# A change to a kernel

A Trainium2 kernel in raw Bass. Each change is traced through the code before it is run; then its result is given, and at the end why.

## The inputs

From the reference program:

~~~python
kernel_name = 'mk_adaln_d1_jaxref_r8_1dbc68'
~~~

The reference program's inputs, by name, type and shape:

~~~text
L0_attn_x: float32 [8, 256, 128]
L0_attn_W_qkv: float32 [384, 128]
L0_attn_W_o: float32 [128, 128]
L0_ffn_gate_weight: float32 [8, 128]
L0_ffn_e_score_correction_bias: float32 [8]
L0_ffn_gate_proj: float32 [8, 64, 128]
L0_ffn_up_proj: float32 [8, 64, 128]
L0_ffn_down_proj: float32 [8, 128, 64]
L0_c: float32 [8, 128]
L0_wmod: float32 [128, 768]
~~~

## The kernel

This version passes the check below. Parts that the changes do not touch are left out, as marked.

~~~python
from contextlib import ExitStack
import numpy as np
import concourse.bass as bass
from concourse import mybir
ALU = mybir.AluOpType
ACT = mybir.ActivationFunctionType
AX = mybir.AxisListType
F32 = mybir.dt.float32
F32R = mybir.dt.float32r
BF16 = mybir.dt.bfloat16
B, S, D = 8, 256, 128
H, DH = 16, 8
# ... lines 13 to 29 left out
E, I = 8, 64
NT = S // 128
EI = E * I
# ... lines 33 to 38 left out
BANK = 512
COMPARE_STEPS = 4 + 2 + 1 + 1
ROUTE = COMPARE_STEPS + 1 + 4
GPAD, EPAD = NG - 1, E - 1
# ... lines 43 to 74 left out
def view(ap, dims):
    return bass.AP(ap.tensor, ap.offset, [list(ap.ap[0])] + [list(d) for d in dims])
def program(nc, x, wqkv, wo, gate_w, bias, w_gu, w_down, c_t, wmod, consts, v_spill, out):
    with ExitStack() as ctx:
        def sb(name, shape, dt=F32):
            return ctx.enter_context(nc.sbuf_tensor(name, shape, dt))
        def sem(name):
            return ctx.enter_context(nc.semaphore(name))
        con = sb("con", [128, C_END])
        wqkv_sb, wo_sb = sb("wqkv_sb", [128, 3, D]), sb("wo_sb", [128, D])
        gw_sb = sb("gw_sb", [128, E])
        bias_sb = sb("bias_sb", [128, NT, E])
# ... lines 87 to 92 left out
        gsign, gabs, gsize = (sb(n, [128, 2, B]) for n in ("gsign", "gabs", "gsize"))
        gates = sb("gates", [128, 2, B])
        gate_row = sb("gate_row", [128, B, 2, D])
        rep_bf = sb("rep_bf", [128, 128], BF16)
# ... lines 97 to 102 stand in the diff
        xn1 = sb("xn1", [128, NT, D])
        h_t = sb("h_t", [128, S])
        q_sb = sb("q_sb", [128, S])
        k_bd = sb("k_bd", [128, NKB, G, KB])
# ... lines 107 to 116 left out
        x1 = sb("x1", [128, 2, NT, D])
        stats2, mv2 = sb("stats2", [128, NT, 6]), sb("mv2", [128, NT, 2])
        veps2, rstd2, negm2, shift2 = (sb(n, [128, NT]) for n in ("veps2", "rstd2", "negm2", "shift2"))
        xn2 = sb("xn2", [128, NT, D])
# ... lines 121 to 123 left out
        ex = sb("ex", [128, NT, E])
        exp1, score, choice = (sb(n, [128, NT, E]) for n in ("exp1", "score", "choice"))
        gsum = sb("gsum", [128, NT, NG + 2 * GPAD])
        allowed = sb("allowed", [128, NT, E + 2 * EPAD])
        gbeat, ebeat = sb("gbeat", [128, NT, NG, 2 * GPAD]), sb("ebeat", [128, NT, E, 2 * EPAD])
        grank = sb("grank", [128, NT, NG])
        rank, wsel, cw = (sb(n, [128, NT, E]) for n in ("rank", "wsel", "cw"))
        wsum, wsum2, rsum = (sb(n, [128, NT]) for n in ("wsum", "wsum2", "rsum"))
        tanh_g, gate_a = sb("tanh_g", [128, EI]), sb("gate_a", [128, EI])
        act, act_w = sb("act", [128, NT, EI]), sb("act_w", [128, NT, EI])
# ... lines 134 to 136 left out
        ps = ctx.enter_context(nc.psum_tensor("ps", [128, 8, BANK], F32))
        OB, W0, W1, W2 = 4, 5, 6, 7
        c_loaded, mod1_loaded, mod_loaded, consts_loaded, qkv_loaded, w_loaded = (
            sem("c_loaded"), sem("mod1_loaded"), sem("mod_loaded"), sem("consts_loaded"), sem("qkv_loaded"),
            sem("w_loaded"))
        mod1_ready = sem("mod1_ready")
# ... lines 143 to 148 stand in the diff
        out_stored, last_ready, last_actw_ready = sem("out_stored"), sem("last_ready"), sem("last_actw_ready")
        xt_ps, k_ps, qv_ps = sem("xt_ps"), sem("k_ps"), sem("qv_ps")
        scores_ps, shifted_ps, pv_ps = sem("scores_ps"), sem("shifted_ps"), sem("pv_ps")
        ot_ps, ont_ps, wo_ps = sem("ot_ps"), sem("ont_ps"), sem("wo_ps")
        h2t_ps, logits_ps, up_ps, actt_ps, down_ps = (
            sem("h2t_ps"), sem("logits_ps"), sem("up_ps"), sem("actt_ps"), sem("down_ps"))
        ln1_stat, ln1_var, xn1_ready = sem("ln1_stat"), sem("ln1_var"), sem("xn1_ready")
        blkmax_ready, rowmax_ready, shift_ready = sem("blkmax_ready"), sem("rowmax_ready"), sem("shift_ready")
        rden_ready, on_ready, x1_ready, ln2_stat, ln2_var, xn2_ready = (
            sem("rden_ready"), sem("on_ready"), sem("x1_ready"), sem("ln2_stat"), sem("ln2_var"), sem("xn2_ready"))
        route_step, cw_ready, gate_a_ready, act_ready, yg_ready = (
            sem("route_step"), sem("cw_ready"), sem("gate_a_ready"), sem("act_ready"), sem("yg_ready"))
        h_ready, q_ready, k_ready, probs_ready, o_ready, ont_ready = (
            sem("h_ready"), sem("q_ready"), sem("k_ready"), sem("probs_ready"), sem("o_ready"), sem("ont_ready"))
        v_kept, v_spilled, v_ready, h2_hi_ready = sem("v_kept"), sem("v_spilled"), sem("v_ready"), sem("h2_hi_ready")
        h2_ready, ex_ready, tanh_ready, actt_ready = (
            sem("h2_ready"), sem("ex_ready"), sem("tanh_ready"), sem("actt_ready"))
        eps1_step, rstd1_step, shift1_ready, eps2_step, rstd2_step, shift2_ready = (
            sem("eps1_step"), sem("rstd1_step"), sem("shift1_ready"), sem("eps2_step"), sem("rstd2_step"),
            sem("shift2_ready"))
        h2_lo_ready, wog_ready, actw_ready, out_ready = (
            sem("h2_lo_ready"), sem("wog_ready"), sem("actw_ready"), sem("out_ready"))
        def wait(eng, s, b, per, k):
            v = b * per + k
            if isinstance(v, int) and v <= 0:
# ... lines 174 to 180 stand in the diff
            return {(B - 2, 1): (0, 1), (B - 1, 0): (2, 3), (B - 1, 1): (0, 1)}.get((b, t), (W0, W1))
        def down_bank(b, t):
            return {B - 2: OB, B - 1: 2 + t}.get(b, W1)
        block = ctx.enter_context(nc.Block())
        @block.sync
        def _(sp):
            def load_x(b):
                wait(sp, x1_ready, b - XBUF, 1, 1)
                sp.dma_start(x_sb[:, b % XBUF], x[b].rearrange("(t p) d -> p t d", p=128)).then_inc(x_loaded[b % XBUF], 16)
            def store(b, tiles):
                src = out_sb if b < B - 1 else out_last
                sp.dma_start(out[b].rearrange("(t p) d -> p t d", p=128)[:, tiles], src[:, tiles])\
                  .then_inc(out_stored, 16)
            def place_values(b):
                wait(sp, v_kept, b, 1, 1)
                sp.dma_start(v_spill[b % VB].rearrange("g (t p) d -> p (g t) d", p=128),
                             v_sb[:].rearrange("p g t d -> p (g t) d")).then_inc(v_spilled, 16)
                wait(sp, v_spilled, b, 16, 16)
                wait(sp, pv_ps, b - VB, PARTS, PARTS)
                for g in range(G):
                    sp.dma_start(v_bd[g * KB:(g + 1) * KB, b % VB, :, :, g * DH:(g + 1) * DH]
# ... lines 202 to 204 left out
            def step(i, pre, tail, ffn):
# ... lines 206 to 209 left out
                if ffn:
                    wait(sp, out_ready, i - 2, 1, 1)
                    store(i - 2, slice(0, NT))
            load_x(0)
            sp.dma_start(wm_sb[:, 0:2 * D], wmod[:, 0:2 * D]).then_inc(mod1_loaded, 16)
            sp.dma_start(con[:], consts).then_inc(consts_loaded, 16)
            sp.dma_start(wqkv_sb[:], wqkv).then_inc(qkv_loaded, 16)
            sp.dma_start(wm_sb[:, 2 * D:], wmod[:, 2 * D:]).then_inc(mod_loaded, 16)
            load_x(1)
            for dst, src in ((wo_sb, wo), (gw_sb, gate_w), (bias_sb, bias), (wgu_sb, w_gu), (wd_sb, w_down)):
                sp.dma_start(dst[:], src).then_inc(w_loaded, 16)
            load_x(2)
# ... lines 222 to 227 stand in the diff
                sp.wait_ge(last_ready, t + 1)
                store(B - 1, slice(t, t + 1))
            sp.wait_ge(out_stored, 16 * (B - 1 + NT))
        @block.gpsimd
        def _(pool):
            def norm_scale(b, var, mv, veps, negm, step_done, rs, rs_done, used, sh, ready):
# ... lines 234 to 236 left out
                nc.gpsimd.tensor_scalar(negm[:], mv[:, :, 0], -1.0, None, ALU.mult).then_inc(step_done, 1)
# ... lines 238 to 241 left out
                nc.gpsimd.tensor_tensor(sh[:], negm[:], rs[:], ALU.mult).then_inc(ready, 1)
            def scale_x(b):
                norm_scale(b, ln1_var, mv1, veps1, negm1, eps1_step, rstd1, rstd1_step, xn1_ready, shift1, shift1_ready)
            def scale_wo(i):
                if i == 0:
                    pool.wait_ge(w_loaded, 5 * 16)
                pool.wait_ge(gate_row_ready, min(i // 2 + 1, 4))
                wait(pool, wo_ps, i, 1, 0)
                nc.gpsimd.tensor_tensor(wo_g[:], wo_sb[:], gate_row[:, i, 0, :], ALU.mult).then_inc(wog_ready, 1)
            def weigh_experts(b, t):
                wait(pool, cw_ready, b, 1, 1)
                wait(pool, act_ready, b, NT, t + 1)
                wait(pool, actt_ps, b, NT, 0)
                nc.gpsimd.tensor_tensor(
                    act_w[:, t, :].rearrange("p (e i) -> p e i", e=E),
                    act[:, t, :].rearrange("p (e i) -> p e i", e=E),
                    view(cw[:, t, :], [[1, E], [0, I]]), ALU.mult).then_inc(actw_ready, 1)
            def scale_x1(i):
                norm_scale(i, ln2_var, mv2, veps2, negm2, eps2_step, rstd2, rstd2_step, xn2_ready, shift2, shift2_ready)
            def low_part(i):
                wait(pool, h2_hi_ready, i, 1, 1)
                wait(pool, up_ps, i, NT, 0)
                nc.gpsimd.tensor_tensor(h2_lo[:], h2_t[:], h2_hi[:].bitcast(F32), ALU.subtract)\
                  .then_inc(h2_lo_ready, 1)
            def add_output(b):
# ... lines 267 to 272 stand in the diff
                if tail:
                    scale_x1(i - 1)
                if ffn:
                    weigh_experts(i - 2, 1)
                if tail:
                    low_part(i - 1)
                if i + 2 < B:
                    scale_x(i + 2)
                if ffn:
                    add_output(i - 2)
                scale_wo(i)
            nc.gpsimd.memset(minus_half[:], -0.5).then_inc(zeroed, 1)
            nc.gpsimd.memset(v_bd[:], 0.0).then_inc(zeroed, 1)
            nc.gpsimd.memset(o_t[:], 0.0).then_inc(zeroed, 1)
            pool.wait_ge(zeroed, 3)
# ... lines 288 to 299 stand in the diff
                wait(act_e, sh_ready, b, 1, 1)
                for t in range(NT):
                    nc.scalar.activation(xn[:, t, :], xs[:, t, :], ACT.Identity, scale=rs[:, t:t + 1],
# ... lines 303 to 306 left out
            def apply_norm2(i):
                wait(act_e, h2t_ps, i, 1, 0)
                normalise(i, x1[:, i % 2], rstd2, shift2, shift2_ready, xn2, xn2_ready)
            def modulate_x(b):
                wait(act_e, xt_ps, b, 1, 1)
                wait(act_e, qv_ps, b, 1, 0)
                nc.scalar.activation(view(h_t[:, 0:1], BY_ROW), ps[:, W0, 0:S], ACT.Identity, scale=mod[:, CA, b:b + 1],
                                     bias=mod[:, SA, b:b + 1]).then_inc(h_ready, 1)
            def keep_q(b):
                wait(act_e, qv_ps, b, 1, 1)
                wait(act_e, scores_ps, b, QT * NHG, 0)
                nc.scalar.activation(q_sb[:], view(ps[:, W0, 0:1], BY_ROW), ACT.Copy).then_inc(q_ready, 1)
            def keep_v(b):
                wait(act_e, qv_ps, b, 1, 1)
                wait(act_e, v_spilled, b, 16, 0)
                nc.scalar.activation(v_sb[:], view(ps[:, W0, S:S + 1], [[NHG * DH, G], [D, NT], [1, NHG * DH]]), ACT.Copy)\
                  .then_inc(v_kept, 1)
            def modulate_h2(i):
                wait(act_e, h2t_ps, i, 1, 1)
                wait(act_e, up_ps, i, NT, 0)
                nc.scalar.activation(h2_t[:], ps[:, W2, 0:S], ACT.Identity, scale=mod[:, CB, i:i + 1],
                                     bias=mod[:, SB, i:i + 1]).then_inc(h2_ready, 1)
            def high_part(i):
                wait(act_e, h2_ready, i, 1, 1)
                wait(act_e, up_ps, i, NT, 0)
                nc.scalar.activation(h2_hi[:], h2_t[:], ACT.Copy).then_inc(h2_hi_ready, 1)
            def route_input(i):
                wait(act_e, logits_ps, i, 1, 1)
                wait(act_e, route_step, i, ROUTE, 0)
                nc.scalar.activation(ex[:].rearrange("p t e -> p (t e)"), ps[:, W2, 0:NT * E], ACT.Exp,
                                     scale=-1.0).then_inc(ex_ready, 1)
            def keep_gates(part):
                wait(act_e, gate_ps, part, 1, 1)
                nc.scalar.activation(gate_row[:, 2 * part:2 * part + 2].rearrange("p b w d -> p (b w d)"),
                                     ps[:, W1, :], ACT.Copy).then_inc(gate_row_ready, 1)
# ... lines 342 to 345 left out
            def keep_on(i):
                wait(act_e, ont_ps, i, 1, 1)
                nc.scalar.activation(on_t[:], ps[:, W2, 0:S], ACT.Copy).then_inc(ont_ready, 1)
            def exponentials(i, t, pair):
                part = t * NPAIR + pair + 1
                wait(act_e, shifted_ps, i, PARTS, part)
                wait(act_e, pv_ps, i - 1, PARTS, part)
                hgs, cols = slice(pair * PAIR, (pair + 1) * PAIR), slice(live(t) * KB, (live(t) + LIVE) * KB)
                nc.scalar.activation(probs[:, t, hgs, cols], ps[:, hgs, cols], ACT.Exp,
                                     scale=float(DH) ** -0.5).then_inc(probs_ready, 1)
            def keep_o(i):
                wait(act_e, pv_ps, i, PARTS, PARTS)
                wait(act_e, ot_ps, i, 1, 0)
                for p0 in (0, OP):
                    nc.scalar.activation(o_t[p0:p0 + VW].rearrange("p a q -> p (a q)"), ps[p0:p0 + VW, OB, :],
                                         ACT.Copy).then_inc(o_ready, 1)
            def tanh_gate(b, t):
                wait(act_e, up_ps, b, NT, t + 1)
                wait(act_e, gate_a_ready, b, NT, t)
                nc.scalar.activation(tanh_g[:], ps[:, up_banks(b, t)[0], :], ACT.Tanh, scale=0.5).then_inc(tanh_ready, 1)
            def keep_act_t(b, t):
# ... lines 367 to 372 stand in the diff
                if ffn:
                    tanh_gate(i - 2, 0)
                exponentials(i, 0, 0)
                if tail:
                    keep_on(i - 1)
                exponentials(i, 0, 1)
                if ffn:
                    tanh_gate(i - 2, 1)
                if tail:
                    apply_norm2(i - 1)
                    modulate_h2(i - 1)
                if ffn:
                    keep_act_t(i - 2, 0)
                    keep_act_t(i - 2, 1)
                if tail:
                    route_input(i - 1)
# ... lines 389 to 394 left out
                if tail:
                    high_part(i - 1)
                exponentials(i, 1, 0)
                exponentials(i, 1, 1)
# ... lines 399 to 411 left out
            modulate_x(0)
            act_e.wait_ge(zeroed, 3)
            keep_q(0)
# ... lines 415 to 434 stand in the diff
                wait(pe, ready, b, NT, NT)
                for t in range(NT):
                    last = nc.tensor.transpose(ps[:, bank, t * 128:(t + 1) * 128], xn[:, t, :], ident)
                last.then_inc(done, 1)
            def transpose_x(b):
                wait(pe, actt_ready, b - 3, NT, 1)
                wait(pe, v_kept, b, 1, 0)
                transpose_norm(b, W0, xn1, xn1_ready, xt_ps)
            def project_qkv(b):
# ... lines 444 to 448 left out
                nc.tensor.matmul(ps[:, W0, 0:S], wqkv_sb[:, 0], h_t[:], start=True, stop=True)
                for t in range(NT):
                    last = nc.tensor.matmul(ps[:, W0, S + t * D:S + (t + 1) * D], h_t[:, t * 128:(t + 1) * 128],
                                            wqkv_sb[:, 2], start=True, stop=True)
                last.then_inc(qv_ps, 1)
            def scores(i, t):
# ... lines 455 to 458 left out
                for n, (kb, lo, hi) in enumerate(key_blocks(t)):
                    for hg in range(NHG):
                        rows = slice(hg * KB, (hg + 1) * KB)
                        at = cell(t, kb, hi) * KB
                        nc.tensor.matmul(
                            view(ps[:, hg, at:at + 1], [[(QBT - 1) * KB, hi - lo + 1], [1, KB]]),
                            k_bd[rows, kb].rearrange("p g k -> p (g k)"),
                            view(q_sb[rows, hi * KB:hi * KB + 1], [[-KB, hi - lo + 1], [1, KB]]),
                            start=(n == 0), stop=False, skip_group_check=True)
                for hg in range(NHG):
                    rows = slice(hg * KB, (hg + 1) * KB)
                    nc.tensor.matmul(
                        view(ps[:, hg, 0:1], [[2 * QBT * KB, 2], [KB, QBT], [1, KB]]), rep_bf[rows],
                        view(mask_bf[rows, 0, 0:1], [[KB, 2], [0, QBT], [1, KB]]),
                        start=False, stop=False, skip_group_check=True).then_inc(scores_ps, 1)
            def subtract_max(i, t, pair):
                wait(pe, shift_ready, i, PARTS, t * NPAIR + pair + 1)
                for hg in range(pair * PAIR, (pair + 1) * PAIR):
                    last = nc.tensor.matmul(ps[:, hg, 0:CELLS * KB], quad_ones[:],
                                            view(shift[:, hg, 0:1], [[0, 3], [1, QBT * KB]]),
                                            start=False, stop=True, skip_group_check=True)
                last.then_inc(shifted_ps, 1)
            def weigh_values(i, t, pair):
# ... lines 482 to 485 left out
                for n, (kb, lo, hi) in enumerate(key_blocks(t)):
                    for g in range(PAIR):
# ... lines 488 to 490 left out
                        last = nc.tensor.matmul(ps[p0:p0 + VW, OB, c0 + lo * KB:c0 + (hi + 1) * KB], v_bd[:, i % VB, kb, hg, :],
                                                view(probs[:, t, hg, at:at + 1], [[-(QBT - 1) * KB, hi - lo + 1], [1, KB]]),
# ... lines 493 to 495 left out
            def logits(b):
                if b == 0:
                    pe.wait_ge(w_loaded, 5 * 16)
                wait(pe, h2_ready, b, 1, 1)
                for t in range(NT):
                    last = nc.tensor.matmul(ps[:, W2, t * E:(t + 1) * E], h2_t[:, t * 128:(t + 1) * 128],
                                            gw_sb[:], start=True, stop=True)
                last.then_inc(logits_ps, 1)
            def up(b, t):
# ... lines 505 to 516 left out
                elif b < B - 2:
                    wait(pe, act_ready, b, NT, t)
                elif b == B - 2:
                    wait(pe, probs_ready, B - 1, PARTS, PARTS - 1)
                else:
                    wait(pe, act_ready, B - 2, NT, NT)
                tok = slice(t * 128, (t + 1) * 128)
                for w in range(2):
                    bank = up_banks(b, t)[w]
                    nc.tensor.matmul(ps[:, bank, :], h2_hi[:, tok], w_hi[:, w], start=True, stop=False)
                    nc.tensor.matmul(ps[:, bank, :], h2_hi[:, tok], w_lo[:, w], start=False, stop=False)
                    last = nc.tensor.matmul(ps[:, bank, :], h2_lo[:, tok], w_hi[:, w], start=False, stop=True)
                last.then_inc(up_ps, 1)
            def transpose_act(b, t):
                if b == B - 1 and t == 1:
                    pe.wait_ge(last_actw_ready, 1)
                else:
                    wait(pe, actw_ready, b, NT, t + 1)
                if b < B - 1:
                    wait(pe, act_ready, b, NT, NT if b < B - 2 else 1)
                else:
                    wait(pe, actt_ready, b - 1, NT, NT)
                for c in range(NC_):
                    last = nc.tensor.transpose(ps[:, W0 + t, c * 128:(c + 1) * 128],
                                               act_w[:, t, c * 128:(c + 1) * 128], ident)
                last.then_inc(actt_ps, 1)
            def down(b, t):
                wait(pe, actt_ready, b, NT, NT if b < B - 2 else t + 1)
                for c in range(NC_):
                    last = nc.tensor.matmul(ps[:, down_bank(b, t), t * D:(t + 1) * D], act_t[:, t, c, :],
                                            wd_sb[:, c, :], start=(c == 0), stop=(c == NC_ - 1))
                last.then_inc(down_ps, 1)
            def transpose_o(i):
                wait(pe, o_ready, i, 2, 2)
                wait(pe, ex_ready, i - 1, 1, 1)
                if i + 1 < B:
                    wait(pe, k_ready, i + 1, 1, 1)
                for t in range(NT):
                    for pair in range(2):
                        at = (t * 2 + pair) * 128
                        last = nc.tensor.transpose(ps[:, W2, at:at + OP + VW], o_t[:, pair, t * 128:(t + 1) * 128],
                                                   con[0:OP + VW, C_ID:C_ID + OP + VW])
                last.then_inc(ot_ps, 1)
            def transpose_on(i):
                wait(pe, on_ready, i, 1, 1)
                for t in range(NT):
                    last = nc.tensor.transpose(ps[:, W2, t * 128:(t + 1) * 128], o_n[:, t, :], ident)
                last.then_inc(ont_ps, 1)
            def output_projection(i):
                wait(pe, ont_ready, i, 1, 1)
                wait(pe, wog_ready, i, 1, 1)
                for t in range(NT):
                    last = nc.tensor.matmul(ps[:, W2, t * D:(t + 1) * D], on_t[:, t * 128:(t + 1) * 128],
                                            wo_g[:], start=True, stop=True)
                last.then_inc(wo_ps, 1)
            def transpose_x1(i):
                wait(pe, x1_ready, i, 1, 1)
                transpose_norm(i, W2, xn2, xn2_ready, h2t_ps)
            def modulation(js, bank):
                for j in js:
                    last = nc.tensor.matmul(ps[:, bank, j * B:(j + 1) * B], wm_sb[:, j * D:(j + 1) * D], silu_c[:],
                                            start=True, stop=True)
                last.then_inc(mod_ps, 1)
            def gates_part(part):
                if part == 0:
                    pe.wait_ge(mod_step, 6)
                if part > 0:
                    pe.wait_ge(gate_row_ready, part)
                for n in range(4):
                    last = nc.tensor.matmul(ps[:, W1, n * D:(n + 1) * D],
# ... lines 587 to 592 stand in the diff
                    pe.wait_ge(mod_loaded, 16)
                    modulation((GA, SB, CB, GB), W2)
                if tail:
                    weigh_values(i - 1, 1, 0)
                    weigh_values(i - 1, 1, 1)
                if ffn:
                    up(i - 2, 0)
                if tail:
                    transpose_o(i - 1)
                subtract_max(i, 0, 0)
                subtract_max(i, 0, 1)
                if tail:
                    transpose_on(i - 1)
                    output_projection(i - 1)
                if ffn:
                    up(i - 2, 1)
                scores(i, 1)
                weigh_values(i, 0, 0)
                weigh_values(i, 0, 1)
# ... lines 612 to 616 left out
                if tail:
                    logits(i - 1)
# ... lines 619 to 622 left out
                subtract_max(i, 1, 0)
                subtract_max(i, 1, 1)
                if i < 2:
                    gates_part(2 * i + 1)
                if ffn:
                    down(i - 2, 0)
                if pre:
# ... lines 630 to 635 stand in the diff
            pe.wait_ge(consts_loaded, 16)
            transpose_x(0)
            pe.wait_ge(qkv_loaded, 16)
            project_qkv(0)
# ... lines 640 to 664 stand in the diff
                for t in range(NT):
                    nc.vector.bn_stats(stats[:, t, :], xs[:, t, :]).then_inc(stat, 1)
                wait(dve, stat, b, NT, NT)
                wait(dve, used, b, 1, 0)
# ... lines 669 to 673 left out
            def keep_k(b):
                wait(dve, k_ps, b, 1, 1)
                wait(dve, scores_ps, b, QT * NHG, 0)
                nc.vector.tensor_tensor(k_bd[:], view(ps[:, W2, 0:1], [[1, NKB], [0, G], [NKB, KB]]),
                                        view(con[:, C_HEAD:C_HEAD + 1], [[0, NKB], [1, G], [0, KB]]),
                                        ALU.mult).then_inc(k_ready, 1)
            def block_max(i, t):
                wait(dve, scores_ps, i, QT * NHG, (t + 1) * NHG)
                wait(dve, rowmax_ready, i - 1, QT, t + 1)
                nc.vector.tensor_reduce(
                    blkmax[:, t, :, live(t):live(t) + LIVE],
                    view(ps[:, 0, live(t) * KB:live(t) * KB + 1], [[BANK, NHG], [KB, LIVE], [1, KB]]),
                    AX.X, ALU.max, apply_transpose=True).then_inc(blkmax_ready, 1)
            def row_maximum(i, t):
                wait(dve, blkmax_ready, i, QT, t + 1)
                wait(dve, shift_ready, i, PARTS, t * NPAIR)
                nc.vector.tensor_reduce(
                    row_max[:], view(blkmax[:, t, 0, 0:1], [[CELLS, NHG], [1, QBT], [QBT, 3]]),
                    AX.X, ALU.max).then_inc(rowmax_ready, 1)
                wait(dve, rowmax_ready, i, QT, t + 1)
                wait(dve, shifted_ps, i, PARTS, t * NPAIR)
                for pair in range(NPAIR):
                    nc.vector.tensor_tensor(
                        shift[:, pair * PAIR:(pair + 1) * PAIR].rearrange("p h (q k) -> p (h q) k", k=KB),
                        view(row_max[:, pair * PAIR, 0:1], [[1, PAIR * QBT], [0, KB]]),
                        view(con[:, C_NI:C_NI + 1], [[0, PAIR * QBT], [1, KB]]), ALU.mult).then_inc(shift_ready, 1)
            def route_chain(b, start):
# ... lines 701 to 705 left out
                def beaten(beat, v, count):
                    pad = count - 1
                    wide, dims = count + 2 * pad, [[1, count], [1, pad]]
                    mine = view(v[:, 0, pad:pad + 1], [[wide, NT], [1, count], [0, pad]])
                    nc.vector.tensor_tensor(beat[:, :, :, 0:pad], view(v[:, 0, 0:1], [[wide, NT]] + dims), mine,
                                            ALU.is_ge).then_inc(earlier_beats, 1)
                    then(nc.vector.tensor_tensor(beat[:, :, :, pad:], view(v[:, 0, count:count + 1], [[wide, NT]] + dims),
# ... lines 713 to 718 left out
            def route_compare(b):
# ... lines 720 to 729 left out
                then(nc.vector.scalar_tensor_tensor(
                    out=allowed[:, :, EPAD:EPAD + E].rearrange("p t (g e) -> p t g e", e=GSZ),
                    in0=view(grank[:], [[NG, NT], [1, NG], [0, GSZ]]), scalar=TOPKG - 0.5,
                    in1=choice[:].rearrange("p t (g e) -> p t g e", e=GSZ), op0=ALU.is_lt, op1=ALU.mult))
                beaten(ebeat, allowed, E)
                assert n[0] == COMPARE_STEPS
            def route_weights(b):
                wait(dve, actw_ready, b, NT, 0)
                n, then, _, rank_of = route_chain(b, COMPARE_STEPS)
                rank_of(rank, ebeat, 2)
                flat = "p t e -> p (t e)"
                then(nc.vector.scalar_tensor_tensor(
                    out=wsel[:].rearrange(flat), in0=rank[:].rearrange(flat), scalar=TOPK - 0.5,
                    in1=score[:].rearrange(flat), op0=ALU.is_lt, op1=ALU.mult))
                then(nc.vector.tensor_reduce(wsum[:], wsel[:], AX.X, ALU.add))
                then(nc.vector.tensor_scalar(wsum2[:], wsum[:], 1e-20, 2.0, ALU.add, ALU.mult))
                then(nc.vector.reciprocal(rsum[:], wsum2[:]))
# ... lines 747 to 760 stand in the diff
                    rden[:].rearrange("p t (a g) -> p (t a) g", g=G),
                    view(ps[:, W2, G * DH:G * DH + 1], [[OP, NT * NHG], [1, G]])).then_inc(rden_ready, 1)
                wait(dve, rden_ready, i, 1, 1)
                nc.vector.tensor_tensor(
                    o_n[:].rearrange("p t (a g d) -> p (t a) g d", a=NHG, g=G),
                    view(ps[:, W2, 0:1], [[OP, NT * NHG], [DH, G], [1, DH]]),
                    view(rden[:, 0, 0:1], [[G, NT * NHG], [1, G], [0, DH]]), ALU.mult).then_inc(on_ready, 1)
            def residual(i):
                wait(dve, wo_ps, i, 1, 1)
                wait(dve, out_ready, i - 2, 1, 1)
                nc.vector.tensor_tensor(x1[:, i % 2], ps[:, W2, 0:NT * D].rearrange("p (t d) -> p t d", t=NT),
                                        x_sb[:, i % XBUF], ALU.add).then_inc(x1_ready, 1)
            def norm2(i):
                wait(dve, x1_ready, i, 1, 1)
                norm_stats(i, x1[:, i % 2], stats2, ln2_stat, mv2, ln2_var, rstd2_step)
            def gate_output(b):
                wait(dve, down_ps, b, NT, NT)
                wait(dve, out_ready, b, 1, 0)
                nc.vector.tensor_tensor(
                    y_g[:], ps[:, down_bank(b, 0), 0:NT * D].rearrange("p (t d) -> p t d", t=NT),
                    view(gate_row[:, b, 1, :], [[0, NT], [1, D]]), ALU.mult).then_inc(yg_ready, 1)
            def finish_output(t):
                b = B - 1
                wait(dve, down_ps, b, NT, t + 1)
                nc.vector.tensor_tensor(y_last[:, t], ps[:, down_bank(b, t), t * D:(t + 1) * D],
                                        gate_row[:, b, 1, :], ALU.mult).then_inc(yg_ready, 1)
                dve.wait_ge(yg_ready, B + t)
                nc.vector.tensor_tensor(out_last[:, t], y_last[:, t], x1[:, b % 2, t], ALU.add)\
                  .then_inc(last_ready, 1)
            def split_low():
                dve.wait_ge(w_parts, 1)
                nc.vector.tensor_tensor(w_lo[:], wgu_sb[:], w_hi[:].bitcast(F32), ALU.subtract).then_inc(w_parts, 1)
            def finish_modulation():
# ... lines 794 to 798 left out
                nc.vector.tensor_scalar(gsign[:], mod[:, GA::3, :], 0.0, 2.0, ALU.is_ge, ALU.mult).then_inc(mod_step, 1)
                nc.vector.scalar_tensor_tensor(out=gabs[:], in0=mod[:, GA::3, :], scalar=-1.0, in1=mod[:, GA::3, :],
                                               op0=ALU.mult, op1=ALU.max).then_inc(mod_step, 1)
                dve.wait_ge(mod_step, 4)
                nc.vector.tensor_scalar(gsize[:], gabs[:], GATE_MIN, None, ALU.max).then_inc(mod_step, 1)
# ... lines 804 to 809 stand in the diff
                if i == 0:
                    finish_modulation()
                if tail:
                    normalise_o(i - 1)
                if ffn:
                    activate(i - 2, 0)
                if tail:
                    residual(i - 1)
                    norm2(i - 1)
                if i + 2 < B:
                    norm1(i + 2)
                if ffn:
                    activate(i - 2, 1)
                block_max(i, 1)
                row_maximum(i, 1)
                if tail:
                    route_compare(i - 1)
                if pre:
                    keep_k(i + 1)
                if i == 0:
                    split_low()
                if ffn:
# ... lines 832 to 837 stand in the diff
            norm1(0)
            dve.wait_ge(tanh_c_ready, 1)
            nc.vector.scalar_tensor_tensor(out=silu2_c[:], in0=ct_t[:], scalar=1.0, in1=ct_sb[:],
                                           op0=ALU.add, op1=ALU.mult).then_inc(silu_step, 1)
            dve.wait_ge(silu_step, 1)
            nc.vector.tensor_scalar(silu_c[:], silu2_c[:], 0.5, None, ALU.mult).then_inc(silu_step, 1)
            dve.wait_ge(mod_ps, 1)
            nc.vector.tensor_copy(mod[:, SA, :], ps[:, W1, SA * B:(SA + 1) * B]).then_inc(mod1_ready, 1)
            nc.vector.tensor_scalar(mod[:, CA, :], ps[:, W1, CA * B:(CA + 1) * B], 1.0, None, ALU.add)\
# ... lines 847 to 852 left out
            dve.wait_ge(zeroed, 3)
            nc.vector.tensor_copy(view(v_bd[:, 0, 0, 0, G * DH:G * DH + 1], [[VW, VB * NKB * NHG], [1, G]]),
                                  view(con[:, C_DEN:C_DEN + 1], [[0, VB * NKB * NHG], [1, G]])).then_inc(dens_made, 1)
# ... lines 856 to 878 stand in the diff
    up = lambda w: t(w.reshape(EI, D).T)
    return {
        "x": t(a["L0_attn_x"]),
# ... lines 882 to 885 left out
        "bias": t(np.broadcast_to(a["L0_ffn_e_score_correction_bias"], (128, NT, E))),
        "w_gu": t(np.stack([up(a["L0_ffn_gate_proj"]), up(a["L0_ffn_up_proj"])], axis=1)),
# ... lines 888 to 901 left out
~~~

## The check

Each version is built for the chip and then run in the instruction-level simulator with its race detector on. The run must end, and the outputs must be finite and agree with the reference within bounds. A version can fail by a data race, a semaphore race, a deadlock, NaN or inf, wrong values, a read of memory that it has not written, or a refusal by the build. The simulator fills memory that was never written with NaN and refuses most reads of bytes that still belong to an earlier tile.

## Change 1, to the kernel above

~~~diff
--- before.py
+++ after.py
@@ -97,6 +97,7 @@
         mask_bf = sb("mask_bf", [128, 2, KB], BF16)
         quad_ones = sb("quad_ones", [128, 128], F32R)
         minus_half = sb("minus_half", [128, NT])
+        idle_bf = sb("idle_bf", [128, BANK], BF16)
         x_sb = sb("x_sb", [128, XBUF, NT, D])
         stats1, mv1 = sb("stats1", [128, NT, 6]), sb("mv1", [128, NT, 2])
         veps1, rstd1, negm1, shift1 = (sb(n, [128, NT]) for n in ("veps1", "rstd1", "negm1", "shift1"))
@@ -143,6 +144,7 @@
         zeroed, silu_step, mod_step, consts_made = sem("zeroed"), sem("silu_step"), sem("mod_step"), sem("consts_made")
         w_parts = sem("w_parts")
         dens_made, pads_made, earlier_beats = sem("dens_made"), sem("pads_made"), sem("earlier_beats")
+        idle_made = sem("idle_made")
         tanh_c_ready, mod_ps, gate_ps, gate_row_ready = (
             sem("tanh_c_ready"), sem("mod_ps"), sem("gate_ps"), sem("gate_row_ready"))
         x_loaded = [sem(f"x_loaded{k}") for k in range(XBUF)]
@@ -174,7 +176,7 @@
                 return
             eng.wait_ge(s, v)
         def steps(step):
-            for i in range(B):
+            for i in range(B - 1):
                 step(i, i + 1 < B, i >= 1, i >= 2)
         ident = con[:, C_ID:C_ID + 128]
         def up_banks(b, t):
@@ -222,6 +224,8 @@
             sp.wait_ge(dens_made, 1)
             place_values(0)
             steps(step)
+            sp.wait_ge(out_ready, B - 2)
+            store(B - 3, slice(0, NT))
             sp.wait_ge(out_ready, B - 1)
             store(B - 2, slice(0, NT))
             for t in range(NT):
@@ -267,6 +271,22 @@
                 wait(pool, yg_ready, b, 1, 1)
                 wait(pool, out_stored, b, 16, 0)
                 nc.gpsimd.tensor_tensor(out_sb[:], y_g[:], x1[:, b % 2], ALU.add).then_inc(out_ready, 1)
+            def last_step():
+                a, z = B - 2, B - 1
+                scale_x1(a)
+                weigh_experts(z - 2, 0)
+                weigh_experts(z - 2, 1)
+                scale_wo(z)
+                low_part(a)
+                add_output(z - 2)
+            def drain():
+                a, z = B - 2, B - 1
+                scale_x1(z)
+                weigh_experts(a, 0)
+                low_part(z)
+                weigh_experts(a, 1)
+                weigh_experts(z, 0)
+                add_output(a)
             def step(i, pre, tail, ffn):
                 if ffn:
                     weigh_experts(i - 2, 0)
@@ -288,12 +308,8 @@
             scale_x(0)
             scale_x(1)
             steps(step)
-            weigh_experts(B - 2, 0)
-            scale_x1(B - 1)
-            weigh_experts(B - 2, 1)
-            low_part(B - 1)
-            weigh_experts(B - 1, 0)
-            add_output(B - 2)
+            last_step()
+            drain()
         @block.scalar
         def _(act_e):
             def normalise(b, xs, rs, sh, sh_ready, xn, ready):
@@ -367,6 +383,37 @@
                 wait(act_e, actt_ps, b, NT, t + 1)
                 nc.scalar.activation(act_t[:, t].rearrange("p c n -> p (c n)"), ps[:, W0 + t, :],
                                      ACT.Copy).then_inc(actt_ready, 1)
+            def last_step():
+                a, z = B - 2, B - 1
+                keep_o(a)
+                tanh_gate(z - 2, 0)
+                exponentials(z, 0, 0)
+                keep_on(a)
+                exponentials(z, 0, 1)
+                tanh_gate(z - 2, 1)
+                apply_norm2(a)
+                exponentials(z, 1, 0)
+                modulate_h2(a)
+                exponentials(z, 1, 1)
+                keep_act_t(z - 2, 0)
+                route_input(a)
+                keep_act_t(z - 2, 1)
+            def drain():
+                a, z = B - 2, B - 1
+                keep_o(z)
+                high_part(a)
+                keep_on(z)
+                tanh_gate(a, 0)
+                tanh_gate(a, 1)
+                modulate_h2(z)
+                high_part(z)
+                route_input(z)
+                tanh_gate(z, 0)
+                keep_act_t(a, 0)
+                tanh_gate(z, 1)
+                keep_act_t(a, 1)
+                keep_act_t(z, 0)
+                keep_act_t(z, 1)
             def step(i, pre, tail, ffn):
                 if tail:
                     keep_o(i - 1)
@@ -415,20 +462,8 @@
             keep_v(0)
             norm1_apply(1)
             steps(step)
-            keep_o(B - 1)
-            tanh_gate(B - 2, 0)
-            keep_on(B - 1)
-            tanh_gate(B - 2, 1)
-            keep_act_t(B - 2, 0)
-            apply_norm2(B - 1)
-            modulate_h2(B - 1)
-            high_part(B - 1)
-            route_input(B - 1)
-            keep_act_t(B - 2, 1)
-            tanh_gate(B - 1, 0)
-            tanh_gate(B - 1, 1)
-            keep_act_t(B - 1, 0)
-            keep_act_t(B - 1, 1)
+            last_step()
+            drain()
         @block.tensor
         def _(pe):
             def transpose_norm(b, bank, xn, ready, done):
@@ -587,6 +622,57 @@
                                             view(gates[:, n % 2, 2 * part + n // 2:2 * part + n // 2 + 1], [[0, 128]]),
                                             ident, start=True, stop=True)
                 last.then_inc(gate_ps, 1)
+            def keep_clock(count, bank):
+                for _ in range(count):
+                    nc.tensor.matmul(ps[:, bank, :], idle_bf[:, 0:128], idle_bf[:], start=True, stop=True)
+            def last_step():
+                a, z = B - 2, B - 1
+                scores(z, 0)
+                weigh_values(a, 1, 0)
+                weigh_values(a, 1, 1)
+                up(z - 2, 0)
+                transpose_o(a)
+                subtract_max(z, 0, 0)
+                subtract_max(z, 0, 1)
+                transpose_on(a)
+                output_projection(a)
+                scores(z, 1)
+                up(z - 2, 1)
+                weigh_values(z, 0, 0)
+                weigh_values(z, 0, 1)
+                subtract_max(z, 1, 0)
+                transpose_x1(a)
+                subtract_max(z, 1, 1)
+                weigh_values(z, 1, 0)
+                transpose_act(z - 2, 0)
+                logits(a)
+                transpose_act(z - 2, 1)
+                weigh_values(z, 1, 1)
+            def drain():
+                a, z = B - 2, B - 1
+                down(z - 2, 0)
+                transpose_o(z)
+                down(z - 2, 1)
+                transpose_on(z)
+                output_projection(z)
+                up(a, 0)
+                up(a, 1)
+                keep_clock(3, 2)
+                transpose_x1(z)
+                keep_clock(3, 2)
+                logits(z)
+                transpose_act(a, 0)
+                up(z, 0)
+                up(z, 1)
+                transpose_act(a, 1)
+                down(a, 0)
+                down(a, 1)
+                keep_clock(4, W0)
+                transpose_act(z, 0)
+                keep_clock(2, W1)
+                transpose_act(z, 1)
+                down(z, 0)
+                down(z, 1)
             def step(i, pre, tail, ffn):
                 scores(i, 0)
                 if i == 0:
@@ -630,6 +716,7 @@
                     project_qkv(i + 1)
                 if ffn:
                     down(i - 2, 1)
+            pe.wait_ge(idle_made, 1)
             pe.wait_ge(silu_step, 2)
             pe.wait_ge(mod1_loaded, 16)
             modulation((SA, CA), W1)
@@ -640,25 +727,8 @@
             pe.wait_ge(consts_made, 4)
             pe.wait_ge(dens_made, 1)
             steps(step)
-            weigh_values(B - 1, 1, 0)
-            weigh_values(B - 1, 1, 1)
-            up(B - 2, 0)
-            transpose_o(B - 1)
-            up(B - 2, 1)
-            transpose_on(B - 1)
-            output_projection(B - 1)
-            transpose_act(B - 2, 0)
-            down(B - 2, 0)
-            transpose_x1(B - 1)
-            logits(B - 1)
-            transpose_act(B - 2, 1)
-            up(B - 1, 0)
-            up(B - 1, 1)
-            down(B - 2, 1)
-            for t in range(NT):
-                transpose_act(B - 1, t)
-            for t in range(NT):
-                down(B - 1, t)
+            last_step()
+            drain()
         @block.vector
         def _(dve):
             def norm_stats(b, xs, stats, stat, mv, var, used):
@@ -747,14 +817,18 @@
                 nc.vector.tensor_tensor(cw[:], wsel[:], view(rsum[:], [[1, NT], [0, E]]), ALU.mult)\
                   .then_inc(cw_ready, 1)
                 assert n[0] == ROUTE
-            def activate(b, t):
+            def gate(b, t):
                 wait(dve, tanh_ready, b, NT, t + 1)
                 wait(dve, act_ready, b, NT, t)
                 nc.vector.scalar_tensor_tensor(out=gate_a[:], in0=tanh_g[:], scalar=1.0, in1=ps[:, up_banks(b, t)[0], :],
                                                op0=ALU.add, op1=ALU.mult).then_inc(gate_a_ready, 1)
+            def gated(b, t):
                 wait(dve, gate_a_ready, b, NT, t + 1)
                 wait(dve, actw_ready, b, NT, 0)
                 nc.vector.tensor_tensor(act[:, t, :], gate_a[:], ps[:, up_banks(b, t)[1], :], ALU.mult).then_inc(act_ready, 1)
+            def activate(b, t):
+                gate(b, t)
+                gated(b, t)
             def normalise_o(i):
                 wait(dve, ot_ps, i, 1, 1)
                 nc.vector.reciprocal(
@@ -804,6 +878,47 @@
                 dve.wait_ge(mod_step, 5)
                 nc.vector.scalar_tensor_tensor(out=gates[:], in0=gsign[:], scalar=-1.0, in1=gsize[:],
                                                op0=ALU.add, op1=ALU.mult).then_inc(mod_step, 1)
+            def apply_norm2_last():
+                wait(dve, rstd2_step, B - 1, 1, 1)
+                wait(dve, h2t_ps, B - 1, 1, 0)
+                for t in range(NT):
+                    nc.vector.tensor_scalar(xn2[:, t, :], x1[:, (B - 1) % 2, t, :], mv2[:, t, 0:1], rstd2[:, t:t + 1],
+                                            ALU.subtract, ALU.mult).then_inc(xn2_ready, 1)
+            def last_step():
+                a, z = B - 2, B - 1
+                block_max(z, 0)
+                row_maximum(z, 0)
+                normalise_o(a)
+                activate(z - 2, 0)
+                residual(a)
+                norm2(a)
+                block_max(z, 1)
+                row_maximum(z, 1)
+                activate(z - 2, 1)
+                route_compare(a)
+                gate_output(z - 2)
+            def drain():
+                a, z = B - 2, B - 1
+                normalise_o(z)
+                route_weights(a)
+                residual(z)
+                norm2(z)
+                gate(a, 0)
+                apply_norm2_last()
+                gated(a, 0)
+                activate(a, 1)
+                route_compare(z)
+                route_weights(z)
+                activate(z, 0)
+                activate(z, 1)
+                wait(dve, act_ready, z, NT, NT)
+                wait(dve, cw_ready, z, 1, 1)
+                nc.vector.tensor_tensor(
+                    act_w[:, 1, :].rearrange("p (e i) -> p e i", e=E), act[:, 1, :].rearrange("p (e i) -> p e i", e=E),
+                    view(cw[:, 1, :], [[1, E], [0, I]]), ALU.mult).then_inc(last_actw_ready, 1)
+                gate_output(a)
+                for t in range(NT):
+                    finish_output(t)
             def step(i, pre, tail, ffn):
                 block_max(i, 0)
                 row_maximum(i, 0)
@@ -832,6 +947,7 @@
                     gate_output(i - 2)
                 if tail:
                     route_weights(i - 1)
+            dve.memset(idle_bf[:], 0.5).then_inc(idle_made, 1)
             dve.memset(blkmax[:], -3e38).then_inc(consts_made, 1)
             dve.memset(gsum[:], -3e38).then_inc(pads_made, 1)
             dve.memset(allowed[:], -3e38).then_inc(pads_made, 1)
@@ -856,23 +972,8 @@
             keep_k(0)
             norm1(1)
             steps(step)
-            normalise_o(B - 1)
-            activate(B - 2, 0)
-            residual(B - 1)
-            norm2(B - 1)
-            activate(B - 2, 1)
-            route_compare(B - 1)
-            activate(B - 1, 0)
-            route_weights(B - 1)
-            activate(B - 1, 1)
-            wait(dve, act_ready, B - 1, NT, NT)
-            wait(dve, cw_ready, B - 1, 1, 1)
-            nc.vector.tensor_tensor(
-                act_w[:, 1, :].rearrange("p (e i) -> p e i", e=E), act[:, 1, :].rearrange("p (e i) -> p e i", e=E),
-                view(cw[:, 1, :], [[1, E], [0, I]]), ALU.mult).then_inc(last_actw_ready, 1)
-            gate_output(B - 2)
-            for t in range(NT):
-                finish_output(t)
+            last_step()
+            drain()
 def launch_inputs(a):
     t = np.ascontiguousarray
     wqkv = a["L0_attn_W_qkv"]
~~~

### Trace

1. The hunks, in order.
 - `idle_bf` [128,512] BF16 is added: 1 KiB per partition.
 - Semaphore `idle_made` is added.
 - `steps` runs i = 0..6 instead of 0..7.
 - Sync stores batch 5 after the loop.
 - Pool gets `last_step` and `drain`. These touch `wo_g`, `act_w`, `h2_lo`, `out_sb`.
 - Scalar gets both as well, with `high_part(6)` moved into `drain` and `apply_norm2(7)` dropped.
 - PE gets `keep_clock`, writing banks 2, W0 = 5 and W1 = 6, and reordered `last_step` and `drain`. It also gets a wait on `idle_made`.
 - Vector splits `activate` into `gate` and `gated`. It adds `apply_norm2_last` (`xn2`, `mv2`, `rstd2`, `xn2_ready`), `last_step`, `drain` and the `idle_bf` memset.

2. Loop count and stores. Sync `step` with `ffn` stores i-2 = 0..4. The lines after the loop store 5 at `out_ready` >= 6 and 6 at >= 7, then two tiles of `out_last`. That gives 7 + 2 = 9 stores, and `16 * (B - 1 + NT)` = 144 = 9*16. `pre` is true for i = 0..6, so batch 7 is still prepared in step 6. The counts agree.

3. `idle_bf`. `dve.memset(idle_bf[:], 0.5)` covers the whole tile, and `pe.wait_ge(idle_made, 1)` stands first on PE. The operands are bf16 [128,128] and [128,512], and the output is one fp32 bank of 512 columns. This is legal and written before it is read.

4. `keep_clock(3, 2)`. Does anything still read bank 2? The last readers are `exponentials(7, 1, 1)` and the block maximum. `transpose_o(7)` has waited for `o_ready` 16, which ACT's `keep_o(7)` raises after waiting for `pv_ps` 32. `keep_o` itself reads OB only, and values 7,1,1 consume the probabilities that the last exponential wrote. `up(7,0)` later overwrites bank 2 with `start=True`, and the Trainium skill's tensor engine page says that matmuls complete in program order. Closed.

5. `keep_clock(4, W0)` and `keep_clock(2, W1)`. The last readers are `keep_act_t(6,0)` and `keep_act_t(6,1)`. `down(6,1)` waits for `actt_ready` 14, so both copies are complete. `transpose_act(7,0)` and `(7,1)` overwrite these banks afterwards on PE. Closed.

6. `apply_norm2_last`. It waits `rstd2_step` 8, from Pool's `scale_x1(7)`, and `h2t_ps` 7, which frees `xn2`. `mv2` and `x1[:,1]` were completed before Pool's chain for batch 7 began, since that chain waits for `ln2_var`. (x - mean)*rstd equals the ACT form. `xn2_ready` goes from 14 to 16. Can two engines' increments meet one wait? The DVE increments follow `h2t_ps` 7, which follows value 14, so the order is fixed.

7. Deadlock, `last_step`.
 - PE order is scores 7,0, then up 5,0, `transpose_o(6)`, the projection, scores 7,1, up 5,1.
 - DVE `residual(6)` needs `wo_ps` 7, which precedes scores 7,1. DVE `activate(5,1)` needs up 5,1, which follows them. `transpose_act(5,0)` needs `act_ready` 12 and `actw_ready` 11. Pool reaches these after `scale_x1(6)`, whose statistics come earlier on DVE.
 - `gate_output(5)` needs `down_ps` 12, and PE puts `transpose_o(7)` in front of `down(5,1)`. That transpose needs `ex_ready` 7 from `route_input(6)`, which asks for `route_step` 6*ROUTE, reached in step 6. No cycle.

8. Deadlock, `drain`.
 - `residual(7)` needs `out_ready` 6, so `add_output(5)`, which sits behind `low_part(6)`. That needs `h2_hi_ready` 7 from `high_part(6)`, second on ACT after `keep_o(7)`. Reached.
 - `gate(6,0)` raises `gate_a_ready` 13, which lets `tanh_gate(6,1)` go. `apply_norm2_last` needs Pool's first drain item. Reached.
 - `low_part(7)` stands before `weigh_experts(6,1)`, and needs `high_part(7)`, hence `transpose_x1(7)`. That is ahead of any PE wait on batch 6 weights. `up(7,1)` needs `act_ready` 14, and `transpose_act(6,1)` needs `actw_ready` 14. Both arrive. The printed lines show no cycle.

9. `act_t` reuse. `keep_act_t(6,0)` waits for `actt_ps` 13, and that transpose follows `down(5,1)` on PE. `keep_act_t(7,0)` waits for 15, which follows `down(6,1)`. Closed by PE order.

10. `act_w` slot 0 reuse. `weigh_experts(7,0)` waits `wait(pool, actt_ps, b, NT, 0)` = 14, so both transposes of batch 6 have finished reading. Closed.

11. `act_w` slot 1 reuse. Batch 7 tile 1 is written by DVE, not Pool: `act_w[:, 1, :]`, preceded by `wait(dve, act_ready, z, NT, NT)` and `wait(dve, cw_ready, z, 1, 1)`. Neither names `actt_ps`. What orders this write after `transpose_act(6,1)`, which reads `act_w[:, 1, ...]`?
 - In the old order PE ran `transpose_act(B - 2, 1)`, `up(B - 1, 0)`, `up(B - 1, 1)`. Then `up_ps` 16 implied the transpose was done, and `tanh_gate(7,1)` and `activate(7,1)` carried that to DVE.
 - The new order is `transpose_act(a, 0)`, `up(z, 0)`, `up(z, 1)`, `transpose_act(a, 1)`. `up_ps` 16 now says nothing about the reading transposes.

12. Other paths to DVE before that write.
 - `gated(7,*)` and `route_weights(7)` wait `actw_ready` 14. This shows that Pool wrote the batch 6 data, not that PE read it.
 - `tanh_ready` 16 comes from ACT after `keep_act_t(a, 0)`, so it carries only `actt_ps` 13. `keep_act_t(a, 1)`, which waits for 14, stands after `tanh_gate(z, 1)`.
 - Pool learns of `actt_ps` 14 in `weigh_experts(z, 0)`, but DVE waits for neither `actw_ready` 15 nor `down_ps` 14 before the write. `gate_output(a)`, with `down_ps` 14, comes after it.
 - `route_compare(7)` has omitted lines. It runs after `logits(7)`, and the printed routing input arrives through `ex_ready` 8, which is raised before all of this.
 No printed edge closes the pair: the PE read of `act_w[:, 1]` for batch 6 and the DVE write for batch 7 are unordered.

13. Batch 6 and 7 PSUM elsewhere. `up(6,1)` on banks 0,1 waits for `probs_ready` 31, so `exponentials(7,1,0)` has read them. `transpose_act(6,0)` waits for `act_ready` 13, which frees W0 and W1 after `gated(6,0)`. `down(6,*)` writes OB after `keep_o(7)`. `finish_output` uses `yg_ready` 8 and 9, matching seven gate outputs plus one or two. No further fault. The wait guarding `up(6,0)` against `gate_output(5)` on W1 lies in the omitted lines.

14. Weighing. The simulated timing would probably finish four short transposes before tanh, two products and the multiply into `act_w[:, 1, :]`, so values would likely be right. A race detector that follows semaphore order still finds a write over bytes whose reader is unordered. Neither a build fault nor a deadlock was found. The forecast is a data race on `act_w[:, 1, :]`, caused by moving `transpose_act(a, 1)` behind `up(z, 1)` and `keep_act_t(a, 1)` behind `tanh_gate(z, 1)`.

Verdict before the run: it fails with a data race (chance of passing: 14 in 100).

### Result

The version failed with a data race.

~~~text
RaceCondition: Single-core race (core 0)
WRITE(act_w) without proper synchronization with prior op READ(act_w) which is PE instruction #1137, but this WRITE is only synchronized with PE instructions through #1136.
Prior Instruction I-2303 :  PE Matmult wait:S[act_ready]>=13 out=[dt.float32@ps_set+3072:[[4096, 128], [1, 128]]] in=[dt.float32@con_set:[[488, 128], [1, 128]], dt.float32@act_w_set+512:[[1024, 128], [1, 128]]] start_tensor_calc=True stop_tensor_calc=True is_transpose=True tile_size=(128, 128) tile_position=(0, 0) 
Current Instruction I-3099 : DVE TensorTensor wait:S[cw_ready]>=8 out=[dt.float32@act_w_set+512:[[1024, 128], [1, 512]]] in=[dt.float32@act_set+512:[[1024, 128], [1, 512]], dt.float32@cw_set+8:[[16, 128], [1, 8], [0, 64]]] op=AluOpType.mult  update:S[last_actw_ready]++1
~~~

## Trying a fix

Steps 11 and 12 found this. READ #1137, with act_ready >= 13, is the first transpose of `transpose_act(a, 1)`; WRITE I-3099, with cw_ready >= 8, is DVE's multiply into `act_w[:, 1, :]`. The write needs `actt_ps` 14, the count Pool uses for slot 0.

~~~diff
--- before.py
+++ after.py
@@ -914,4 +914,5 @@
                 wait(dve, act_ready, z, NT, NT)
                 wait(dve, cw_ready, z, 1, 1)
+                wait(dve, actt_ps, z, NT, 0)
                 nc.vector.tensor_tensor(
                     act_w[:, 1, :].rearrange("p (e i) -> p e i", e=E), act[:, 1, :].rearrange("p (e i) -> p e i", e=E),
~~~

With z = 7 the wait is for 14, raised by the last of the four transposes, so all reads of slot 1 precede the write. Increments 15 and 16 come later on PE, after those counted. No cycle appears: `transpose_act(a, 1)` needs `actw_ready` 14 and `act_ready` 13, which DVE's earlier products already require or supply. The remaining risk is a second fault behind the first, such as a PSUM bank reused in the drain under a left-out wait. Chance of passing: 88 in 100.

The patched version passed the check.

The run confirms that one wait for `actt_ps` 14 closes the pair. The patched version was not run on a chip. The patch cures the fault with the edge needed and keeps all of the change, PE order included; it gives up only the overlap of DVE's multiply into `act_w[:, 1, :]` with `transpose_act(a, 1)`, which was the fault. The forecast's risk of a second fault did not show.

## Why change 1 failed

The rule that decides the case comes from the message: a write must be synchronized with the earlier read of the same bytes. The Trainium skill's architecture overview calls unsynced concurrent access to the same memory a real hazard. Before the change, `transpose_act(B - 2, 1)` stood before `up(B - 1, 0)` on PE, so `up_ps` 16 covered the read. Whether chip timing would let the write overtake the read was not run.

The trace in hindsight. The forecast before the first run was right. Step 11 decided it, and step 12 excluded the other paths; both hold. The result does not test step 14's guess that the transposes "would probably finish" first. Step 12 on `route_compare(7)` and step 13 on the guard of `up(6,0)` rested on left-out lines. For the first, the message settles the point: it says that the write is synchronized with PE only through #1136, so the left-out lines held no edge that covers the read. For the second, the pass of the patched version shows that the check found no fault there, nor any deadlock in what steps 7 and 8 walked through.

To carry over. When a read is moved behind a later instruction on its queue, find every writer on another engine that reuses those bytes and relied on that later instruction's semaphore to cover the read. Here the batch 7 write to `act_w[:, 1, :]` relied on `up_ps` 16, and on `tanh_ready` 15 and 16, which ACT raised after `keep_act_t(B - 2, 1)`, and named no `actt_ps` wait.
